# A change to a kernel

A Trainium2 kernel in raw Bass. Each change is traced through the code before it is run; then its result is given, and at the end why.

## The inputs

The reference program's inputs, by name, type and shape:

~~~text
L0_attn_x: float32 [4, 1024, 256]
L0_attn_time_decay: float32 [256]
L0_attn_time_first: float32 [256]
L0_attn_time_shift: float32 [1, 1, 256]
L0_attn_Wk: float32 [256, 256]
L0_attn_Wv: float32 [256, 256]
L0_attn_Wr: float32 [256, 256]
L0_attn_Wck: float32 [1024, 256]
L0_attn_Wcv: float32 [256, 1024]
L0_attn_Wcr: float32 [256, 256]
L0_attn_ln1_w: float32 [256]
L0_attn_ln1_b: float32 [256]
L0_attn_ln2_w: float32 [256]
L0_attn_ln2_b: float32 [256]
L0_ffn_We: float32 [8, 256, 256]
L0_ffn_be: float32 [8, 256]
L0_ffn_Wg: float32 [256, 8]
L0_ffn_bg: float32 [8]
~~~

## The kernel

This version passes the check below. Parts that the changes do not touch are left out, as marked.

~~~python
import concourse.bass as bass
from concourse import mybir
from contextlib import ExitStack
P = 128
B = 4
T = 1024
C = 256
KC = C // P
U = 512
TU = U // P
NU = B * T // U
E = 8
HID = 4 * C
HB = HID // P
Q = E // 2
EPS = 1e-5
KVR0 = 0
WG0 = KVR0 + KC * 3 * C
WE0 = WG0 + KC * E
WCK0 = WE0 + KC * E * C
WCR0 = WCK0 + KC * HID
WCV0 = WCR0 + KC * C
# ... lines 23 to 30 stand in the diff
    ALU, ACT = mybir.AluOpType, mybir.ActivationFunctionType
    x_u = x.rearrange("b (h t p) c -> (b h) p t c", h=T // U, p=P)
    out_u = out.rearrange("b (h t p) c -> (b h) p t c", h=T // U, p=P)
    with ExitStack() as ctx:
        def sb(name, shape, dt=f32):
            return ctx.enter_context(nc.sbuf_tensor(name, shape, dt))
        def sem(name):
            return ctx.enter_context(nc.semaphore(name))
        w_hi, w_lo = sb("w_hi", [P, WCV0], f32r), sb("w_lo", [P, WCV0], f32r)
        wcv_hi, wcv_lo = sb("wcv_hi", [P, WCOLS - WCV0], f32r), sb("wcv_lo", [P, WCOLS - WCV0], f32r)
        keep = sb("keep", [P, 2 * NU * TU * C])
        h2 = keep[:, 0:KC * NU * U].rearrange("p (k n) -> p k n", k=KC)
        z = keep[:, KC * NU * U:].rearrange("p (u n) -> p u n", u=NU)
        raw_a = keep[:, 0:KC * NU * U]
# ... lines 45 to 58 stand in the diff
        nrm2 = sb("nrm2", [P, TU * C])
        xnT_hi, xnT_lo = sb("xnT_hi", [P, KC, U], f32r), sb("xnT_lo", [P, KC, U], f32r)
        h = sb("h", [P, KC, U + 1])
        xx_hi, xx_lo = sb("xx_hi", [P, KC, U], f32r), sb("xx_lo", [P, KC, U], f32r)
        acc = sb("acc", [P, 2, TU * C])
        kg = sb("kg", [P, KC, U])
        vv = sb("vv", [P, KC, U])
        rr = sb("rr", [P, KC, U])
        ep = sb("ep", [P, 2, KC, U])
        sl = sb("sl", [P, KC, U + 1])
        mm = sb("mm", [P, KC, U + 1])
# ... lines 70 to 73 left out
        ve1, r1, nb1 = (sb(n, [P, 2, TU]) for n in ("ve1", "r1", "nb1"))
        half_neg = sb("half_neg", [P, 2, TU])
        ve3, r3, nb3 = (sb(n, [P, TU]) for n in ("ve3", "r3", "nb3"))
        lg, top = sb("lg", [P, TU, E]), sb("top", [P, TU, E])
# ... lines 78 to 89 stand in the diff
        kc_bank, rc_bank = bank[4:6], bank[2:4]
        out_bank = [bank[6:8], bank[0:2]]
        vec_loaded, be_loaded = sem("vec_loaded"), sem("be_loaded")
        w_loaded = [sem(f"w_loaded{i}") for i in range(5)]
        hi_split, lo_split = sem("hi_split"), sem("lo_split")
        ts_ready, consts_ready = sem("ts_ready"), sem("consts_ready")
# ... lines 96 to 117 stand in the diff
        m_ready, ep_clipped, s_ready, d_ready, aa_ready = (sem(n) for n in (
            "m_ready", "ep_clipped", "s_ready", "d_ready", "aa_ready"))
        wkv_own = sem("wkv_own")
        ln1_own, ve1_ready, nb1_ready = sem("ln1_own"), sem("ve1_ready"), sem("nb1_ready")
        h_first = sem("h_first")
        xxx_ready, xx_lo_ready = sem("xxx_ready"), sem("xx_lo_ready")
        g_ready, r1_ready, r3_ready = sem("g_ready"), sem("r1_ready"), sem("r3_ready")
        xn_ready, nrm_ready, z_ready = sem("xn_ready"), sem("nrm_ready"), sem("z_ready")
        a_ready = sem("a_ready")
        ep_own, ts_own = sem("ep_own"), sem("ts_own")
        v_used, y_own, y_ready = sem("v_used"), sem("y_own"), sem("y_ready")
# ... lines 129 to 148 left out
        def from_zero(eng, semaphore, value):
            if not isinstance(value, int) or value > 0:
                eng.wait_ge(semaphore, value)
        def stand_alone(eng, *waits):
            values = [n if isinstance(n, int) else eng.to_reg(n) for _, n in waits]
            eng.wait_ge(vec_loaded, 16)
            for (semaphore, _), n in zip(waits, values):
                from_zero(eng, semaphore, n)
# ... lines 157 to 162 left out
        xxx = nrm[:, :].rearrange("p (k n) -> p k n", k=KC)
        @block.sync
        def _(sp):
            sp.dma_start(xb[:, :].rearrange("p (t c) -> p t c", t=TU), x_u[0]).then_inc(x_loaded, 16)
            sp.dma_start(vec[:, :], vectors).then_inc(vec_loaded, 16)
# ... lines 168 to 174 stand in the diff
                sp.wait_ge(nrm_ready, u)
                sp.dma_start(xb[:, :].rearrange("p (t c) -> p t c", t=TU), x_u[u]).then_inc(x_loaded, 16)
            with sp.Fori(1, NU) as u:
                load_x(u)
            with sp.Fori(0, NU) as u:
                sp.wait_ge(out_ready, 2 * u + 2)
                sp.dma_start(out_u[u], z[:, u, :].rearrange("p (t c) -> p t c", t=TU)).then_inc(stored, 16)
            sp.wait_ge(stored, 16 * NU)
        @block.tensor
        def _(pe):
            mul = nc.tensor.matmul
            def wh(col, n=P):
                return w_hi[:, col:col + n]
            def wl(col, n=P):
                return w_lo[:, col:col + n]
# ... lines 190 to 199 stand in the diff
                    last.then_inc(hT_done, 1)
            def xn_transposes(u):
                pe.wait_ge(xn_ready, u + 1)
                for k in range(KC):
                    pe.wait_ge(kv_read, 4 * u + k + 1)
# ... lines 205 to 208 left out
            def project(u, ps, i):
                for k in range(KC):
                    col = KVR0 + k * 3 * C + i * P
                    mul(ps[:, :], wh(col), xx_hi[:, k, :], start=(k == 0), stop=False)
                    mul(ps[:, :], wh(col), xx_lo[:, k, :], start=False, stop=False)
                    last = mul(ps[:, :], wl(col), xx_hi[:, k, :], start=False, stop=(k == KC - 1))
                return last
            def project_kv(u, i):
# ... lines 217 to 260 stand in the diff
                            last = nc.tensor.transpose(ring[YT_F[i]][:, at:at + P],
                                                       ep[:, 0, k, t * P:(t + 1) * P], ident)
                    last.then_inc(yT_done, 1)
            def h2_transposes(u):
                pe.wait_ge(nrm2_ready, u + 1)
                for k in range(KC):
                    pe.wait_ge(x1_ready, 2 * u + k + 1)
                    for t in range(TU):
# ... lines 269 to 288 stand in the diff
                from_zero(pe, moe_added, 32 * u + max(2 * (f - 2), 0))
                ps = moe_bank[f % 3]
                ts = slice(t * P, (t + 1) * P)
                for k in range(KC):
                    col = WE0 + k * E * C + q * 2 * C
                    mul(ps[:, :], xnT_hi[:, k, ts], wh(col, 2 * C), start=(k == 0), stop=False)
                    mul(ps[:, :], xnT_hi[:, k, ts], wl(col, 2 * C), start=False, stop=False)
                    last = mul(ps[:, :], xnT_lo[:, k, ts], wh(col, 2 * C), start=False, stop=(k == KC - 1))
                last.then_inc(moe_done, 1)
# ... lines 298 to 321 stand in the diff
            for i in range(4):
                project_kv(0, i)
            step(0, first=True)
# ... lines 325 to 330 left out
            def hidden(u, par, j):
# ... lines 332 to 335 left out
                ps = kc_bank[j % 2]
                for k in range(KC):
                    col = WCK0 + k * HID + j * P
# ... lines 339 to 342 left out
            def receptance(u, par, i):
                from_zero(pe, rc_ready, 2 * u + i - 1)
                for t in (2 * i, 2 * i + 1):
                    ps = rc_bank[i][:, (t % 2) * C:(t % 2 + 1) * C]
                    ts = slice(t * P, (t + 1) * P)
                    for k in range(KC):
                        col = WCR0 + k * C
# ... lines 350 to 353 left out
            def values(u, par, j):
# ... lines 355 to 359 left out
                for t in range(TU):
                    ps = out_bank[par][t // 2][:, (t % 2) * C:(t % 2 + 1) * C]
                    ts = slice(t * P, (t + 1) * P)
                    col = slice(j * C, (j + 1) * C)
# ... lines 364 to 387 left out
        def _(act):
            act_fn = nc.scalar.activation
            def split_hi(i):
                act.wait_ge(w_loaded[i], 16)
                for hi, _, src in parts(*CHUNKS[i]):
                    act_fn(hi, src, ACT.Copy).then_inc(hi_split, 1)
            def h_read(u):
                act.wait_ge(h_first, u + 1)
                for k in range(KC):
                    act.wait_ge(hT_done, 2 * u + k + 1)
                    act_fn(h[:, k, 1:U + 1], ring[HT_F[k]][:, :], ACT.Identity,
                           bias=v(V_LN1B, k), scale=v(V_LN1W, k)).then_inc(h_ready, 1)
            def xx_split(u):
                act.wait_ge(xxx_ready, 2 * u + 2)
                from_zero(act, r_done, 2 * u)
                act_fn(xx_hi[:, :, :], xxx, ACT.Copy).then_inc(xx_hi_ready, 1)
            def xn_read(u):
# ... lines 405 to 436 stand in the diff
                act_fn(sl[:, :, 1:U + 1], sl[:, :, 1:U + 1], ACT.Ln).then_inc(ln_ready, 1)
            def exp_d(u):
                act.wait_ge(d_ready, u + 1)
                act_fn(ep[:, 0], kg[:, :, :], ACT.Exp).then_inc(ed_ready, 1)
                act_fn(ep[:, 1], kg[:, :, :], ACT.Exp, scale=-1.0).then_inc(ed_ready, 1)
            def sigmoid_d(u):
                act.wait_ge(aa_ready, 2 * u + 2)
                for k in range(KC):
                    act_fn(ep[:, 1, k, :], kg[:, k, :], ACT.Sigmoid, bias=v(V_U, k)).then_inc(sg_ready, 1)
            def h2_read(u):
                for k in range(KC):
                    act.wait_ge(h2T_done, 2 * u + k + 1)
                    act_fn(h2[:, k, u * U:(u + 1) * U] if isinstance(u, int) else h2[:, k, bass.ds(u * U, U)],
# ... lines 450 to 456 stand in the diff
                                  bias=nb3[:, t:t + 1], scale=r3[:, t:t + 1])
                last.then_inc(nrm2_ready, 1)
            def copy_xn(u):
                stand_alone(act, (xn_ready, u + 1))
                act_fn(z[:, u, :], xn[:, :], ACT.Copy).then_inc(z_copied, 1)
            def keep_x(u, par):
                act.wait_ge(x_loaded, 16 * (u + 1))
                from_zero(act, z_ready, u - 1)
                act_fn(acc[:, par, :], xb[:, :], ACT.Copy).then_inc(x_kept, 1)
# ... lines 466 to 505 stand in the diff
                step(2 * i + 1, 1)
                step(2 * i + 2, 0)
# ... lines 508 to 542 left out
        def _(dve):
            tt, ts_, stt = nc.vector.tensor_tensor, nc.vector.tensor_scalar, nc.vector.scalar_tensor_tensor
            scan = nc.vector.tensor_tensor_scan
            copy = nc.vector.tensor_copy
            def tile(buf, t, n=1):
                return buf[:, t * C:(t + n) * C]
            def split_lo(i):
                dve.wait_ge(hi_split, SPLIT[i])
                for hi, lo, src in parts(*CHUNKS[i]):
                    tt(lo, src, hi, ALU.subtract).then_inc(lo_split, 1)
            def ln1_stats(u):
                dve.wait_ge(x_loaded, 16 * (u + 1))
                for t in range(TU):
                    nc.vector.bn_stats(st1[:, t, :], tile(xb, t)).then_inc(ln1_own, 1)
            def ln1_variances(u):
                stand_alone(dve, (ln1_own, 8 * u + 4))
                for t in range(TU):
                    nc.vector.bn_aggr(mv1[:, t, :], st1[:, t, :]).then_inc(ln1_own, 1)
                dve.wait_ge(ln1_own, 8 * u + 8)
                ts_(ve1[:, 0, :], mv1[:, :, 1], EPS, None, ALU.add).then_inc(ve1_ready, 1)
                ts_(ve1[:, 1, :], mv1[:, :, 1], 1.0 + EPS, EPS * EPS, ALU.mult, ALU.add).then_inc(ve1_ready, 1)
# ... lines 564 to 567 left out
            def h_column(start):
                if start:
                    copy(h[:, :, 0], vec[:, V_TS:V_TS + KC]).then_inc(h_first, 1)
                else:
                    copy(h[:, :, 0], h[:, :, U]).then_inc(h_first, 1)
            def xxx_mix(u, next_starts, last=False):
                for k in range(KC):
                    dve.wait_ge(a_ready, 2 * u + k + 1)
                    stt(xxx[:, k, :], h[:, k, 0:U], tsd[:, 1, k:k + 1], xxx[:, k, :],
                        ALU.mult, ALU.add).then_inc(xxx_ready, 1)
# ... lines 578 to 595 stand in the diff
                dve.wait_ge(gates_own, 13 * u + 4)
                tt(dif[:, :], top[:, :, 0], top[:, :, 1], ALU.subtract).then_inc(dif_ready, 1)
                for t in range(TU):
                    nc.vector.max_index(idx[:, t, :], top[:, t, :], lg[:, t, :]).then_inc(gates_own, 1)
                dve.wait_ge(gates_own, 13 * u + 8)
                copy(idxf[:, :, :], idx[:, :, 0:2]).then_inc(gates_own, 1)
                dve.wait_ge(gates_own, 13 * u + 9)
# ... lines 603 to 625 stand in the diff
                a = tile(acc[:, par], t)
                stt(a, moe_bank[f % 3][:, n * C:(n + 1) * C], gate[:, t, 2 * q + n:2 * q + n + 1], a,
                    ALU.mult, ALU.add).then_inc(moe_added, 1)
            def add_experts(u, par, f):
                add_expert(u, par, f, 0)
                add_expert(u, par, f, 1)
            def add_y(u):
                dve.wait_ge(z_copied, u + 1)
                for i in range(2):
                    dve.wait_ge(yT_done, 2 * u + i + 1)
                    zi = z[:, u, 2 * i * C:2 * (i + 1) * C]
                    tt(zi, zi, ring[YT_F[i]][:, :], ALU.add).then_inc(x1_ready, 1)
            def ln2_stats(u):
# ... lines 639 to 644 stand in the diff
                dve.wait_ge(ln2_own, 8 * u + 8)
                ts_(ve3[:, :], mv2[:, :, 1], EPS, None, ALU.add).then_inc(ve3_ready, 1)
            def ln2_coefficients(u):
                dve.wait_ge(r3_ready, u + 1)
                stt(nb3[:, :], mv2[:, :, 0], -1.0, r3[:, :], ALU.mult, ALU.mult).then_inc(nb3_ready, 1)
            def wkv_max(u, start):
                from_zero(dve, g_ready, u)
                if start:
                    nc.vector.memset(mm[:, :, 0], 0.0).then_inc(wkv_own, 1)
                else:
                    copy(mm[:, :, 0], mm[:, :, U]).then_inc(wkv_own, 1)
                dve.wait_ge(wkv_own, 4 * u + 1)
                for k in range(KC):
                    dve.wait_ge(kv_read, 4 * u + k + 1)
                    scan(mm[:, k, 1:U + 1], kg[:, k, :], zero1[:, 0:1].to_broadcast([P, U]),
                         mm[:, k, 0:1], ALU.max, ALU.max).then_inc(m_ready, 1)
            def wkv_clip(u):
                dve.wait_ge(eg_ready, 2 * u + 2)
                ts_(ep[:, :, :, :], ep[:, :, :, :], 1.0, None, ALU.min).then_inc(ep_clipped, 1)
                dve.wait_ge(ep_clipped, u + 1)
            def wkv_carry(u, start):
                if start:
                    nc.vector.memset(sl[:, :, 0], 0.0).then_inc(wkv_own, 1)
                    nc.vector.memset(s_last[:, :], 1.0).then_inc(wkv_own, 1)
                else:
                    copy(sl[:, :, 0], sl[:, :, U]).then_inc(wkv_own, 2)
            def wkv_sum(u):
                dve.wait_ge(wkv_own, 4 * u + 3)
                for k in range(KC):
                    scan(sl[:, k, 1:U + 1], ep[:, 1, k, :], ep[:, 0, k, :], s_last[:, k:k + 1],
                         ALU.mult, ALU.add).then_inc(m_ready, 1)
                dve.wait_ge(m_ready, 4 * u + 4)
                copy(s_last[:, :], sl[:, :, U]).then_inc(s_ready, 1)
# ... lines 678 to 680 left out
            def wkv_clip_a(u, start):
# ... lines 682 to 686 left out
                else:
                    copy(aa[:, :, 0], aa[:, :, U]).then_inc(wkv_own, 1)
            def wkv_cv(u):
                dve.wait_ge(kv_read, 4 * u + 4)
                stt(ep[:, 0], ep[:, 0], 1.0, vv[:, :, :], ALU.min, ALU.mult).then_inc(ep_own, 1)
            def wkv_aa(u):
                dve.wait_ge(ep_own, 2 * u + 2)
                dve.wait_ge(wkv_own, 4 * u + 4)
                for k in range(KC):
# ... lines 696 to 754 stand in the diff
            ln1_variances(0)
            ts_row = vec[:, V_TS:V_TS + KC]
            ts_(tsd[:, 0, :], ts_row, 1.0, None, ALU.add).then_inc(ts_ready, 1)
            ts_(tsd[:, 1, :], ts_row, -1.0, None, ALU.mult).then_inc(ts_ready, 1)
            ts_(tsd[:, 2, :], ts_row, -1.0, 1.0, ALU.mult, ALU.add).then_inc(ts_ready, 1)
            h_column(True)
            ln1_coefficients(0)
            split_lo(0)
# ... lines 763 to 769 stand in the diff
            step(0, 0, True, first=True)
            with dve.Fori(0, (NU - 4) // 2) as i:
                step(2 * i + 1, 1, False)
                step(2 * i + 2, 0, True)
            step(NU - 3, 1, False)
            step(NU - 2, 0, True, second_last=True)
            step(NU - 1, 1, False, last=True)
            add_y(NU - 1)
            ln2_stats(NU - 1)
            ln2_coefficients(NU - 1)
            x2_hi, x2_lo = (xx_hi, xnT_hi), (xx_lo, xnT_lo)
            def x2_mix(u, half):
                dve.wait_ge(h2_ready, 2 * NU)
                from_zero(dve, x2_hi_ready, u)
                for k in range(KC):
                    ts_(xxx[:, k, :], h2[:, k, bass.ds(u * U, U)], tsd[:, 2, k:k + 1], None,
                        ALU.mult).then_inc(x2_own, 1)
# ... lines 787 to 830 left out
        def _(pool):
            tt, ts_ = nc.gpsimd.tensor_tensor, nc.gpsimd.tensor_scalar
            def tile(buf, t):
                return buf[:, t * C:(t + 1) * C]
# ... lines 835 to 842 left out
            def make_xn(u):
                stand_alone(pool, (xnT_done, 2 * u), (z_copied, u))
                for t in range(TU):
                    last = ts_(tile(xn, t), tile(xb, t), r1[:, 0, t:t + 1], nb1[:, 0, t:t + 1],
                               ALU.mult, ALU.add)
                last.then_inc(xn_ready, 1)
            def scale_h(u):
                for k in range(KC):
                    stand_alone(pool, (h_ready, 2 * u + k + 1), (hT_done, 2 * u + 2))
                    ts_(xxx[:, k, :], h[:, k, 1:U + 1], tsd[:, 0, k:k + 1], 0.0,
                        ALU.mult, ALU.add).then_inc(a_ready, 1)
            def make_g(u):
                pool.wait_ge(m_ready, 4 * u + 2)
# ... lines 856 to 868 stand in the diff
                pool.wait_ge(sg_ready, 2 * u + 2)
                tt(ep[:, 0], ep[:, 0], ep[:, 1], ALU.mult).then_inc(y_own, 1)
                pool.wait_ge(y_own, 2 * u + 1)
                tt(ep[:, 0], ep[:, 0], aa[:, :, 0:U], ALU.add).then_inc(y_own, 1)
# ... lines 873 to 894 stand in the diff
                step(2 * i + 2, 0)
            step(NU - 3, 1)
            step(NU - 2, 0, second_last=True)
# ... lines 898 to 906 left out
def kernel(**inputs):
# ... lines 908 to 917 left out
    kvr = np.concatenate([a["attn_Wk"].T, a["attn_Wv"].T, a["attn_Wr"].T], axis=1)
    we = a["ffn_We"].transpose(1, 0, 2).reshape(C, E * C)
    weights = np.concatenate([rows(w) for w in (
        kvr, a["ffn_Wg"], we, a["attn_Wck"].T, a["attn_Wcr"].T, a["attn_Wcv"].T)], axis=1)
# ... lines 922 to 929 stand in the diff
    nc = bacc.Bacc("TRN2", target_bir_lowering=False, num_devices=1, dynamic_dma_scratch_size=256)
    aps = [nc.dram_tensor(k, val.shape, mb.dt.float32, kind="ExternalInput").ap() for k, val in arrays.items()]
    aps.append(nc.dram_tensor(_OUT[0], _OUT[1], mb.dt.float32, kind="ExternalOutput").ap())
    rwkv_moe(nc, *aps)
    return run_bass_kernel_spmd(nc, [arrays], core_ids=[0]).results[0][_OUT[0]]
~~~

## The check

Each version is built for the chip and then run in the instruction-level simulator with its race detector on. The run must end, and the outputs must be finite and agree with the reference within bounds. A version can fail by a data race, a semaphore race, a deadlock, NaN or inf, wrong values, a read of memory that it has not written, or a refusal by the build. The simulator fills memory that was never written with NaN and refuses most reads of bytes that still belong to an earlier tile.

## Change 1, to the kernel above

~~~diff
--- before.py
+++ after.py
@@ -23,8 +23,9 @@
 WCOLS = WCV0 + HB * C
 V_LN1W, V_LN1B, V_LN2W, V_LN2B, V_TS, V_U = (KC * i for i in range(6))
 V_BG = 6 * KC
-V_IOTA = V_BG + TU * E
-V_ID = V_IOTA + TU * E
+V_BE_S, V_BE_G, V_GT_S, V_GT_G = (V_BG + 1 + i for i in range(4))
+V_IOTA = V_BG + 5
+V_ID = V_IOTA + E
 VCOLS = V_ID + P
 def rwkv_moe(nc, x, weights, vectors, be, out):
     f32, f32r, u32 = mybir.dt.float32, mybir.dt.float32r, mybir.dt.uint32
@@ -45,14 +46,15 @@
         RAW_A = KC * NU * U
         raw_b = keep[:, 2 * RAW_A - (WCOLS - RAW_A):2 * RAW_A]
         vec = sb("vec", [P, VCOLS])
-        be_sb = sb("be_sb", [E, C])
+        be3 = sb("be3", [3 * E, C], f32r)
+        gate3 = sb("gate3", [P, TU, 3 * E])
+        gate = gate3[:, :, 0:E]
         tsd = sb("tsd", [P, 3, KC])
         zero1 = sb("zero1", [P, 1])
         def v(col, kc=0):
             return vec[:, col + kc:col + kc + 1]
         ident = vec[:, V_ID:V_ID + P]
-        iota = vec[:, V_IOTA:V_IOTA + TU * E].rearrange("p (t e) -> p t e", t=TU)
-        bg = vec[:, V_BG:V_BG + TU * E].rearrange("p (t e) -> p t e", t=TU)
+        iota = vec[:, V_IOTA:V_IOTA + E].unsqueeze(1).to_broadcast([P, TU, E])
         xb = sb("xb", [P, TU * C])
         xn = sb("xn", [P, TU * C])
         nrm = sb("nrm", [P, TU * C])
@@ -78,12 +80,14 @@
         idx = sb("idx", [P, TU, E], u32)
         idxf = sb("idxf", [P, TU, 2])
         dif = sb("dif", [P, TU])
+        ex = sb("ex", [P, TU])
         tw = sb("tw", [P, 2, TU])
         hot = (lg, top)
-        gate = sb("gate", [P, TU, E])
-        gT = mm[0:E, 0, 0:U]
+        lgT = ep[0:E, 1, 0, :]
+        gT3 = xx_lo[0:3 * E, 1, :]
+        be_raw = nrm2[0:3 * E, 0:C]
         bank = [ctx.enter_context(nc.psum_tensor(f"bank{i}", [P, U], f32)) for i in range(8)]
-        XN_F, R_F, HT_F, YT_F, BIAS_F, H2_F, KV_F = (0, 1), (2, 5), (3, 4), (6, 7), (8, 9), (10, 11), range(12, 16)
+        XN_F, R_F, HT_F, YT_F, BIAS_F, H2_F, KV_F = (0, 1), (2, 3), (4, 5), (6, 7), (8, 9), (10, 11), range(12, 16)
         ring = [bank[f % 4] for f in range(16)]
         moe_bank = bank[4:7]
         logit_bank = gT_bank = bank[7]
@@ -96,22 +100,25 @@
         x_loaded = sem("x_loaded")
         hT_done, xnT_done = sem("hT_done"), sem("xnT_done")
         kv_done, r_done = sem("kv_done"), sem("r_done")
-        logits_done, gT_done = sem("logits_done"), sem("gT_done")
+        logits_done, logits_turned, gT_done = (sem(n) for n in (
+            "logits_done", "logits_turned", "gT_done"))
         bias_done = sem("bias_done")
         yT_done, h2T_done = sem("yT_done"), sem("h2T_done")
         moe_done = sem("moe_done")
         xnT_hi_ready, h_ready = sem("xnT_hi_ready"), sem("h_ready")
         kv_read, r_read = sem("kv_read"), sem("r_read")
-        tw_ready, gT_ready = sem("tw_ready"), sem("gT_ready")
+        lgT_ready, ex_ready, gT_ready = sem("lgT_ready"), sem("ex_ready"), sem("gT_ready")
+        be_hi_ready = sem("be_hi_ready")
         eg_ready, ln_ready, ed_ready, sg_ready = (sem(n) for n in (
             "eg_ready", "ln_ready", "ed_ready", "sg_ready"))
         xx_hi_ready = sem("xx_hi_ready")
         h2_ready = sem("h2_ready")
         nrm2_ready, z_copied, x_kept = sem("nrm2_ready"), sem("z_copied"), sem("x_kept")
         xnT_lo_ready = sem("xnT_lo_ready")
-        logits_read, dif_ready, gates_own, gates_ready = (sem(n) for n in (
-            "logits_read", "dif_ready", "gates_own", "gates_ready"))
-        acc_init = sem("acc_init")
+        logits_read, dif_ready, gates_own, gT_split, gates_ready = (sem(n) for n in (
+            "logits_read", "dif_ready", "gates_own", "gT_split", "gates_ready"))
+        tw_own, be_ready = sem("tw_own"), sem("be_ready")
+        acc_biased = sem("acc_biased")
         moe_added = sem("moe_added")
         x1_ready = sem("x1_ready")
         ln2_own, ve3_ready, nb3_ready = sem("ln2_own"), sem("ve3_ready"), sem("nb3_ready")
@@ -168,7 +175,8 @@
             for i, (a, b) in enumerate(CHUNKS):
                 sp.dma_start(raw(a, b), weights[:, a:b]).then_inc(w_loaded[i], 16)
                 if i == 0:
-                    sp.dma_start(be_sb[:, :], be).then_inc(be_loaded, 16)
+                    for n in range(3):
+                        sp.dma_start(be_raw[n * E:(n + 1) * E, :], be).then_inc(be_loaded, 16)
             def load_x(u):
                 sp.wait_ge(x_kept, u)
                 sp.wait_ge(xn_ready, u)
@@ -190,10 +198,7 @@
             def h_transposes(u):
                 pe.wait_ge(nrm_ready, u + 1)
                 for k in range(KC):
-                    if k == 0:
-                        from_zero(pe, kv_read, 4 * u)
-                    else:
-                        from_zero(pe, xnT_lo_ready, 2 * (u - 1) + 1)
+                    from_zero(pe, xnT_lo_ready, 2 * (u - 1) + k + 1)
                     for t in range(TU):
                         last = nc.tensor.transpose(ring[HT_F[k]][:, t * P:(t + 1) * P],
                                                    nrm[:, t * C + k * P:t * C + (k + 1) * P], ident)
@@ -217,44 +222,41 @@
                 if i == 0:
                     pe.wait_ge(xx_lo_ready, u + 1)
                     pe.wait_ge(xx_hi_ready, u + 1)
-                if isinstance(u, int) and u <= 1:
-                    pe.wait_ge(h_ready, 2)
-                    from_zero(pe, r_read, 2 * u)
-                if i < 2:
-                    from_zero(pe, acc_init, 2 * (u - 1) + i + 1)
+                if i < 2 and isinstance(u, int) and u == 0:
+                    pe.wait_ge(h_ready, i + 1)
+                elif i < 2:
+                    pe.wait_ge(acc_biased, 2 * (u - 1) + i + 1)
+                elif isinstance(u, int) and u <= 1:
+                    from_zero(pe, r_read, (i - 1) * u)
                 else:
-                    from_zero(pe, h2_ready, 2 * (u - 2) + i - 1)
+                    pe.wait_ge(h2_ready, 2 * (u - 2) + i - 1)
                 project(u, ring[KV_F[i]], i).then_inc(kv_done, 1)
             def project_r(u, i):
-                if i == 0:
-                    pe.wait_ge(kv_read, 4 * u + 3)
-                else:
-                    pe.wait_ge(xnT_lo_ready, 2 * u + 2)
+                pe.wait_ge(kv_read, 4 * u + 3 + i)
                 project(u, ring[R_F[i]], 4 + i).then_inc(r_done, 1)
             def logits(u):
                 pe.wait_ge(xnT_lo_ready, 2 * u + 2)
                 pe.wait_ge(xnT_hi_ready, 2 * u + 2)
-                from_zero(pe, gT_ready, u)
-                for t in range(TU):
-                    ps = logit_bank[:, t * E:(t + 1) * E]
-                    ts = slice(t * P, (t + 1) * P)
-                    for k in range(KC):
-                        col = WG0 + k * E
-                        mul(ps, xnT_hi[:, k, ts], wh(col, E), start=(k == 0), stop=False)
-                        mul(ps, xnT_hi[:, k, ts], wl(col, E), start=False, stop=False)
-                        last = mul(ps, xnT_lo[:, k, ts], wh(col, E), start=False, stop=(k == KC - 1))
+                from_zero(pe, gT_split, u)
+                for k in range(KC):
+                    col = WG0 + k * E
+                    mul(logit_bank[0:E, :], wh(col, E), xnT_hi[:, k, :], start=(k == 0), stop=False)
+                    mul(logit_bank[0:E, :], wl(col, E), xnT_hi[:, k, :], start=False, stop=False)
+                    last = mul(logit_bank[0:E, :], wh(col, E), xnT_lo[:, k, :], start=False, stop=(k == KC - 1))
                 last.then_inc(logits_done, 1)
+            def logit_transposes(u):
+                stand_alone(pe, (lgT_ready, u + 1))
+                for t in range(TU):
+                    last = nc.tensor.transpose(logit_bank[:, t * E:(t + 1) * E],
+                                               lgT[:, t * P:(t + 1) * P], ident[0:E, 0:E])
+                last.then_inc(logits_turned, 1)
             def y_transposes(u):
                 pe.wait_ge(y_ready, u + 1)
                 for i in range(2):
                     if isinstance(u, int) and u == NU - 1:
-                        pe.wait_ge(h2_ready, 2 * u)
-                    elif i == 0:
-                        pe.wait_ge(r_read, 2 * (u + 1) + 1)
-                    elif not (isinstance(u, int) and u == NU - 2):
-                        pe.wait_ge(h_ready, 2 * (u + 2) + 1)
+                        pe.wait_ge(h2_ready, 2 * (u - 1) + i + 1)
                     else:
-                        pe.wait_ge(kv_read, 4 * NU)
+                        pe.wait_ge(r_read, 2 * (u + 1) + i + 1)
                     for t in (2 * i, 2 * i + 1):
                         for k in range(KC):
                             at = (t % 2) * C + k * P
@@ -269,20 +271,19 @@
                         last = nc.tensor.transpose(ring[H2_F[k]][:, t * P:(t + 1) * P],
                                                    nrm2[:, t * C + k * P:t * C + (k + 1) * P], ident)
                     last.then_inc(h2T_done, 1)
+            def gate_transposes(u):
+                pe.wait_ge(gates_ready, u + 1)
+                for t in range(TU):
+                    last = nc.tensor.transpose(gT_bank[0:3 * E, t * P:(t + 1) * P], gate3[:, t, :], ident)
+                last.then_inc(gT_done, 1)
             def gate_bias(u, last=False):
-                pe.wait_ge(gates_ready, u + 1)
-                for t in range(TU):
-                    mm_last = nc.tensor.transpose(gT_bank[0:E, t * P:(t + 1) * P], gate[:, t, :], ident)
-                mm_last.then_inc(gT_done, 1)
-                pe.wait_ge(gT_ready, u + 1)
-                for i in range(2):
-                    if i == 1:
-                        pe.wait_ge(r_read, 2 * u + 2)
-                    elif not last:
-                        pe.wait_ge(h_ready, 2 * (u + 1) + 2)
-                    for t in (2 * i, 2 * i + 1):
+                pe.wait_ge(gT_split, u + 1)
+                for i, tiles in enumerate(((2, 3), (0, 1))):
+                    if not last:
+                        pe.wait_ge(h_ready, 2 * (u + 1) + i + 1)
+                    for t in tiles:
                         mm_last = mul(ring[BIAS_F[i]][:, (t % 2) * C:(t % 2 + 1) * C],
-                                   gT[:, t * P:(t + 1) * P], be_sb[:, :], start=True, stop=True)
+                                      gT3[:, t * P:(t + 1) * P], be3[:, :], start=True, stop=True)
                     mm_last.then_inc(bias_done, 1)
             def experts(u, f):
                 t, q = f // Q, f % Q
@@ -298,24 +299,29 @@
             def step(u, first=False, last=False):
                 xn_transposes(u)
                 project_r(u, 0)
+                project_r(u, 1)
+                logits(u)
                 if not last:
                     h_transposes(u + 1)
-                logits(u)
-                project_r(u, 1)
                 if not first:
                     y_transposes(u - 1)
-                gate_bias(u, last)
                 if first:
                     pe.wait_ge(hi_split, SPLIT[2])
                     pe.wait_ge(lo_split, SPLIT[2])
+                    pe.wait_ge(be_ready, 1)
                 for f in range(TU * Q):
                     if f in (9, 11, 13, 15) and not last:
                         project_kv(u + 1, (f - 9) // 2)
                     experts(u, f)
-                    if f == 4 and not first:
+                    if f == 0:
+                        logit_transposes(u)
+                    if f == 2:
+                        gate_transposes(u)
+                    if f == 3:
+                        gate_bias(u, last)
+                    if f == 8 and not first:
                         h2_transposes(u - 1)
             pe.wait_ge(vec_loaded, 16)
-            pe.wait_ge(be_loaded, 16)
             h_transposes(0)
             pe.wait_ge(hi_split, SPLIT[0])
             pe.wait_ge(lo_split, SPLIT[0])
@@ -405,32 +411,34 @@
                 for k in range(KC):
                     act.wait_ge(xnT_done, 2 * u + k + 1)
                     act_fn(xnT_hi[:, k, :], ring[XN_F[k]][:, :], ACT.Copy).then_inc(xnT_hi_ready, 1)
-            def kv_out(u):
-                for i in range(4):
-                    act.wait_ge(kv_done, 4 * u + i + 1)
-                    if i == 0:
-                        from_zero(act, sg_ready, 2 * u)
-                    if i == 2:
-                        from_zero(act, v_used, u)
-                    act_fn((kg, vv)[i // 2][:, i % 2, :], ring[KV_F[i]][:, :],
-                           ACT.Copy).then_inc(kv_read, 1)
+            def kv_out(u, i):
+                act.wait_ge(kv_done, 4 * u + i + 1)
+                if i == 0:
+                    from_zero(act, sg_ready, 2 * u)
+                if i == 2:
+                    from_zero(act, v_used, u)
+                act_fn((kg, vv)[i // 2][:, i % 2, :], ring[KV_F[i]][:, :], ACT.Copy).then_inc(kv_read, 1)
             def r_out(u, i):
                 act.wait_ge(r_done, 2 * u + i + 1)
                 from_zero(act, y_ready, u)
                 act_fn(rr[:, i, :], ring[R_F[i]][:, :], ACT.Sigmoid).then_inc(r_read, 1)
-            def top_weights(u):
+            def lgT_read(u):
+                act.wait_ge(logits_done, u + 1)
+                from_zero(act, y_ready, u)
+                act_fn(lgT, logit_bank[0:E, :], ACT.Identity, bias=vec[0:E, V_BG:V_BG + 1]).then_inc(lgT_ready, 1)
+            def top_exp(u):
                 act.wait_ge(dif_ready, u + 1)
-                act_fn(tw[:, 0, :], dif[:, :], ACT.Sigmoid).then_inc(tw_ready, 1)
-                act_fn(tw[:, 1, :], dif[:, :], ACT.Sigmoid, scale=-1.0).then_inc(tw_ready, 1)
+                act_fn(ex[:, :], dif[:, :], ACT.Exp, scale=-1.0).then_inc(ex_ready, 1)
             def gT_read(u):
                 act.wait_ge(gT_done, u + 1)
-                act.wait_ge(g_ready, u + 1)
-                act_fn(gT, gT_bank[0:E, :], ACT.Copy).then_inc(gT_ready, 1)
+                act.wait_ge(r_done, 2 * u + 2)
+                act_fn(gT3, gT_bank[0:3 * E, :], ACT.Identity, bias=0.0,
+                       scale=vec[0:3 * E, V_GT_G:V_GT_G + 1]).then_inc(gT_ready, 1)
             def exp_g(u):
-                nc.scalar.preload_act_table_set("natural_log_exp_and_others")
                 act.wait_ge(g_ready, u + 1)
                 from_zero(act, yT_done, 2 * u)
                 act_fn(ep[:, 0], kg[:, :, :], ACT.Exp).then_inc(eg_ready, 1)
+                act.wait_ge(logits_turned, u + 1)
                 act_fn(ep[:, 1], kg[:, :, :], ACT.Exp, scale=-1.0).then_inc(eg_ready, 1)
             def ln_s(u):
                 act.wait_ge(s_ready, u + 1)
@@ -450,7 +458,6 @@
                            ring[H2_F[k]][:, :], ACT.Identity,
                            bias=v(V_LN2B, k), scale=v(V_LN2W, k)).then_inc(h2_ready, 1)
             def ln2_norm(u):
-                from_zero(act, h2T_done, 2 * u)
                 stand_alone(act, (nb3_ready, u + 1))
                 for t in range(TU):
                     last = act_fn(nrm2[:, t * C:(t + 1) * C], z[:, u, t * C:(t + 1) * C], ACT.Identity,
@@ -466,40 +473,47 @@
             def step(u, par, first=False, last=False):
                 xn_read(u)
                 r_out(u, 0)
+                r_out(u, 1)
+                nc.scalar.preload_act_table_set("natural_log_exp_and_others")
+                lgT_read(u)
                 if not last:
                     h_read(u + 1)
-                top_weights(u)
-                r_out(u, 1)
-                gT_read(u)
                 if first:
-                    split_hi(1)
                     split_hi(2)
                 exp_g(u)
+                top_exp(u)
+                gT_read(u)
                 if not last:
                     xx_split(u + 1)
                 if first:
                     split_hi(3)
                     split_hi(4)
+                ln_s(u)
                 if not first:
                     ln2_norm(u - 1)
-                ln_s(u)
                 if not last:
                     copy_xn(u + 1)
+                exp_d(u)
+                if not last:
+                    keep_x(u + 1, 1 - par)
                 if not first:
                     h2_read(u - 1)
-                exp_d(u)
-                if not last:
-                    keep_x(u + 1, 1 - par)
                 sigmoid_d(u)
                 if not last:
-                    kv_out(u + 1)
+                    for i in range(4):
+                        kv_out(u + 1, i)
             act.wait_ge(vec_loaded, 16)
             keep_x(0, 0)
             split_hi(0)
             h_read(0)
             xx_split(0)
+            split_hi(1)
+            act.wait_ge(be_loaded, 3 * 16)
+            act_fn(be3[:, :], be_raw, ACT.Identity, bias=0.0,
+                   scale=vec[0:3 * E, V_BE_G:V_BE_G + 1]).then_inc(be_hi_ready, 1)
             copy_xn(0)
-            kv_out(0)
+            for i in range(4):
+                kv_out(0, i)
             step(0, 0, first=True)
             act.wait_ge(lo_split, SPLIT[4])
             with act.Fori(0, (NU - 2) // 2) as i:
@@ -578,18 +592,15 @@
                 if not last:
                     dve.wait_ge(xxx_ready, 2 * u + 2)
                     h_column(next_starts)
-            def xx_low(u):
-                dve.wait_ge(xx_hi_ready, u + 1)
-                tt(xx_lo[:, :, :], xxx, xx_hi[:, :, :], ALU.subtract).then_inc(xx_lo_ready, 1)
             def xn_low(u):
                 for k in range(KC):
                     dve.wait_ge(xnT_hi_ready, 2 * u + k + 1)
                     tt(xnT_lo[:, k, :], ring[XN_F[k]][:, :], xnT_hi[:, k, :],
                        ALU.subtract).then_inc(xnT_lo_ready, 1)
-            def gates(u):
-                dve.wait_ge(logits_done, u + 1)
-                tt(lg[:, :, :], logit_bank[:, 0:TU * E].rearrange("p (t e) -> p t e", t=TU), bg,
-                   ALU.add).then_inc(logits_read, 1)
+            def choose_experts(u):
+                dve.wait_ge(logits_turned, u + 1)
+                copy(lg[:, :, :], logit_bank[:, 0:TU * E].rearrange("p (t e) -> p t e", t=TU)).then_inc(
+                    logits_read, 1)
                 stand_alone(dve, (logits_read, u + 1))
                 for t in range(TU):
                     nc.vector.max(top[:, t, :], lg[:, t, :]).then_inc(gates_own, 1)
@@ -603,23 +614,40 @@
                 for n in range(2):
                     tt(hot[n][:, :, :], iota, idxf[:, :, n:n + 1].to_broadcast([P, TU, E]),
                        ALU.is_equal).then_inc(gates_own, 1)
+            def weigh_experts(u):
+                dve.wait_ge(ex_ready, u + 1)
+                ts_(tw[:, 0, :], ex[:, :], 1.0, None, ALU.add).then_inc(tw_own, 1)
+                dve.wait_ge(tw_own, 3 * u + 1)
+                nc.vector.reciprocal(tw[:, 0, :], tw[:, 0, :]).then_inc(tw_own, 1)
+                dve.wait_ge(tw_own, 3 * u + 2)
+                tt(tw[:, 1, :], ex[:, :], tw[:, 0, :], ALU.mult).then_inc(tw_own, 1)
+                dve.wait_ge(tw_own, 3 * u + 3)
                 dve.wait_ge(gates_own, 13 * u + 11)
-                dve.wait_ge(tw_ready, 2 * u + 2)
                 for n in range(2):
                     tt(hot[n][:, :, :], hot[n][:, :, :], tw[:, n, :].unsqueeze(2).to_broadcast([P, TU, E]),
                        ALU.mult).then_inc(gates_own, 1)
                 dve.wait_ge(gates_own, 13 * u + 13)
-                tt(gate[:, :, :], hot[0][:, :, :], hot[1][:, :, :], ALU.add).then_inc(gates_ready, 1)
-            def start_acc(u, par):
+                from_zero(dve, gT_done, u)
+                tt(gate3[:, :, :].rearrange("p t (s e) -> p t s e", s=3),
+                   hot[0][:, :, :].unsqueeze(2).to_broadcast([P, TU, 3, E]),
+                   hot[1][:, :, :].unsqueeze(2).to_broadcast([P, TU, 3, E]), ALU.add).then_inc(gates_ready, 1)
+            def split_gates(u):
+                dve.wait_ge(gT_ready, u + 1)
+                stt(gT3, gT_bank[0:3 * E, :], vec[0:3 * E, V_GT_S:V_GT_S + 1], gT3,
+                    ALU.mult, ALU.add).then_inc(gT_split, 1)
+            def add_bias(u, par, i):
+                dve.wait_ge(bias_done, 2 * u + i + 1)
                 dve.wait_ge(x_kept, u + 1)
-                for i in range(2):
-                    dve.wait_ge(bias_done, 2 * u + i + 1)
-                    a = tile(acc[:, par], 2 * i, 2)
-                    tt(a, a, ring[BIAS_F[i]][:, :], ALU.add).then_inc(acc_init, 1)
+                if i == 1:
+                    dve.wait_ge(moe_added, 32 * u + 16)
+                a = acc[:, par, 2 * (1 - i) * C:2 * (2 - i) * C]
+                tt(a, a, ring[BIAS_F[i]][:, :], ALU.add).then_inc(acc_biased, 1)
             def add_expert(u, par, f, n):
                 t, q = f // Q, f % Q
                 if f == 0 and n == 0:
-                    dve.wait_ge(acc_init, 2 * u + 2)
+                    dve.wait_ge(x_kept, u + 1)
+                if f == TU * Q // 2 and n == 0:
+                    dve.wait_ge(acc_biased, 2 * u + 1)
                 if n == 0:
                     dve.wait_ge(moe_done, TU * Q * u + f + 1)
                 dve.wait_ge(moe_added, 32 * u + 2 * f + n)
@@ -639,6 +667,7 @@
                 stand_alone(dve, (x1_ready, 2 * u + 2))
                 for t in range(TU):
                     nc.vector.bn_stats(st2[:, t, :], z[:, u, t * C:(t + 1) * C]).then_inc(ln2_own, 1)
+            def ln2_variances(u):
                 stand_alone(dve, (ln2_own, 8 * u + 4))
                 for t in range(TU):
                     nc.vector.bn_aggr(mv2[:, t, :], st2[:, t, :]).then_inc(ln2_own, 1)
@@ -696,59 +725,75 @@
                     scan(aa[:, k, 1:U + 1], ep[:, 1, k, :], ep[:, 0, k, :], aa[:, k, 0:1],
                          ALU.mult, ALU.add).then_inc(aa_ready, 1)
             def step(u, par, start, first=False, last=False, second_last=False):
-                wkv_max(u, start)
                 xn_low(u)
-                gates(u)
+                wkv_carry(u, start)
                 if first:
                     split_lo(1)
+                    split_lo(2)
+                    dve.wait_ge(be_hi_ready, 1)
+                    stt(be3[:, :], be_raw, vec[0:3 * E, V_BE_S:V_BE_S + 1], be3[:, :],
+                        ALU.mult, ALU.add).then_inc(be_ready, 1)
                 else:
                     add_y(u - 1)
-                if not last:
-                    xxx_mix(u + 1, next_starts=start, last=second_last)
+                choose_experts(u)
                 if not first:
                     ln2_stats(u - 1)
-                if first:
-                    split_lo(2)
-                start_acc(u, par)
+                weigh_experts(u)
+                dve.wait_ge(gates_ready, u + 1)
                 add_expert(u, par, 0, 0)
-                wkv_carry(u, start)
-                wkv_clip(u)
                 add_expert(u, par, 0, 1)
                 if not first:
+                    ln2_variances(u - 1)
+                add_expert(u, par, 1, 0)
+                split_gates(u)
+                add_expert(u, par, 1, 1)
+                wkv_clip(u)
+                if not last:
+                    xxx_mix(u + 1, next_starts=start, last=second_last)
+                add_expert(u, par, 2, 0)
+                wkv_sum(u)
+                add_expert(u, par, 2, 1)
+                if not first:
                     ln2_coefficients(u - 1)
-                if not last:
-                    xx_low(u + 1)
-                add_expert(u, par, 1, 0)
-                wkv_sum(u)
-                add_expert(u, par, 1, 1)
-                add_experts(u, par, 2)
                 add_experts(u, par, 3)
+                add_expert(u, par, 4, 0)
+                add_bias(u, par, 0)
+                add_expert(u, par, 4, 1)
+                add_expert(u, par, 5, 0)
                 wkv_d(u)
-                add_experts(u, par, 4)
-                add_expert(u, par, 5, 0)
+                add_expert(u, par, 5, 1)
+                add_experts(u, par, 6)
+                add_expert(u, par, 7, 0)
                 wkv_clip_a(u, start)
-                add_expert(u, par, 5, 1)
+                add_expert(u, par, 7, 1)
                 wkv_cv(u)
-                add_experts(u, par, 6)
+                add_expert(u, par, 8, 0)
                 wkv_aa(u)
-                for f in (7, 8, 9, 10, 11):
-                    add_experts(u, par, f)
+                add_expert(u, par, 8, 1)
+                add_expert(u, par, 9, 0)
+                add_bias(u, par, 1)
+                add_expert(u, par, 9, 1)
+                add_experts(u, par, 10)
                 if first:
                     split_lo(3)
                     split_lo(4)
+                add_expert(u, par, 11, 0)
+                if not last and not second_last:
+                    ln1_stats(u + 2)
+                add_expert(u, par, 11, 1)
                 add_expert(u, par, 12, 0)
                 if not last and not second_last:
-                    ln1_stats(u + 2)
+                    ln1_variances(u + 2)
                 add_expert(u, par, 12, 1)
                 add_expert(u, par, 13, 0)
-                if not last and not second_last:
-                    ln1_variances(u + 2)
+                if not last:
+                    wkv_max(u + 1, not start and not first)
                 add_expert(u, par, 13, 1)
-                add_experts(u, par, 14)
-                add_expert(u, par, 15, 0)
+                add_expert(u, par, 14, 0)
                 if not last and not second_last:
                     ln1_coefficients(u + 2)
-                add_expert(u, par, 15, 1)
+                add_expert(u, par, 14, 1)
+                add_experts(u, par, 15)
             nc.vector.memset(zero1[:, :], 0.0).then_inc(ts_own, 1)
             nc.vector.memset(half_neg[:, :, :], -0.5).then_inc(consts_ready, 1)
             ln1_stats(0)
@@ -763,7 +808,7 @@
             dve.wait_ge(ts_ready, 3)
             dve.wait_ge(ts_own, 1)
             xxx_mix(0, next_starts=False)
-            xx_low(0)
+            wkv_max(0, True)
             ln1_stats(1)
             ln1_variances(1)
             ln1_coefficients(1)
@@ -856,13 +901,16 @@
                 tt(kg[:, :, :], kg[:, :, :], mm[:, :, 0:U], ALU.subtract).then_inc(g_ready, 1)
             def ln2_rstd(u):
                 pool.wait_ge(ve3_ready, u + 1)
-                from_zero(pool, nrm2_ready, u)
                 tt(r3[:, :], ve3[:, :], half_neg[:, 0, :], ALU.pow).then_inc(r3_ready, 1)
             def add_acc(u, par):
                 pool.wait_ge(nrm2_ready, u + 1)
                 pool.wait_ge(moe_added, 32 * (u + 1))
                 tt(z[:, u, :], z[:, u, :], acc[:, par, :], ALU.add).then_inc(z_ready, 1)
-            def finish_wkv(u):
+            def xx_low(u):
+                pool.wait_ge(xx_hi_ready, u + 1)
+                from_zero(pool, bias_done, 2 * u)
+                tt(xx_lo[:, :, :], xxx, xx_hi[:, :, :], ALU.subtract).then_inc(xx_lo_ready, 1)
+            def finish_wkv(u, between=None):
                 pool.wait_ge(aa_ready, 2 * u + 2)
                 tt(ep[:, 0], vv[:, :, :], aa[:, :, 0:U], ALU.subtract).then_inc(v_used, 1)
                 pool.wait_ge(v_used, u + 1)
@@ -873,22 +921,28 @@
                 pool.wait_ge(y_own, 2 * u + 2)
                 tt(ep[:, 0], ep[:, 0], rr[:, :, :], ALU.mult).then_inc(y_ready, 1)
             def step(u, par, first=False, last=False, second_last=False):
-                make_g(u)
-                if not last:
+                if not last:
+                    make_xn(u + 1)
                     scale_h(u + 1)
-                    make_xn(u + 1)
                 if not first:
                     ln2_rstd(u - 1)
+                if not last:
+                    xx_low(u + 1)
+                if not first:
                     add_acc(u - 1, 1 - par)
                 finish_wkv(u)
                 if not last and not second_last:
                     ln1_norm(u + 2)
+                if not last:
+                    make_g(u + 1)
             pool.wait_ge(consts_ready, 1)
             ln1_norm(0)
             make_xn(0)
             pool.wait_ge(ts_ready, 3)
             scale_h(0)
+            xx_low(0)
             ln1_norm(1)
+            make_g(0)
             step(0, 0, first=True)
             with pool.Fori(0, (NU - 4) // 2) as i:
                 step(2 * i + 1, 1)
@@ -922,8 +976,9 @@
     vectors = np.concatenate(
         [column(a["attn_" + n]) for n in ("ln1_w", "ln1_b", "ln2_w", "ln2_b")]
         + [column(a["attn_time_shift"]), column(a["attn_time_first"]),
-           np.broadcast_to(np.tile(a["ffn_bg"], TU), (P, TU * E)),
-           np.broadcast_to(np.tile(np.arange(E, dtype=np.float32), TU), (P, TU * E)),
+           np.pad(a["ffn_bg"].reshape(E, 1), ((0, P - E), (0, 0))),
+           np.repeat(np.float32([[0, 1, 0, 1], [0, 1, 1, -1], [1, -1, 0, 1], [0, 0, 0, 0]]), (E, E, E, P - 3 * E), axis=0),
+           np.broadcast_to(np.arange(E, dtype=np.float32), (P, E)),
            np.eye(P, dtype=np.float32)], axis=1)
     arrays = {"x": a["attn_x"], "weights": weights, "vectors": vectors, "be": a["ffn_be"]}
     arrays = {k: np.ascontiguousarray(val) for k, val in arrays.items()}
~~~

### Trace

1. Hunks in order:
   - Constants: `V_BG` shrinks to one column; four split-mask columns and an untiled iota follow.
   - Buffers: `be3` and `gate3` (3E wide), `ex`; views `lgT` in `ep`, `gT3` in `xx_lo`, `be_raw` in `nrm2`. Ring frames of R and HT swap.
   - Semaphores: `logits_turned`, `lgT_ready`, `ex_ready`, `gT_split`, `be_hi_ready`, `tw_own`, `be_ready`, `acc_biased`.
   - SP: three `be` DMAs.
   - PE: new ring waits, turned logits, gate transposes, late bias.
   - ACT: `lgT_read`, `top_exp`, scaled `gT_read`, new order; `h2T_done` wait removed.
   - DVE: weights from `ex`, `split_gates`, `add_bias`; `wkv_max` moves one step ahead.
   - Pool: takes `xx_low`; `nrm2_ready` wait removed; `make_g` moves ahead.
   - Host: new vector columns.

2. Columns. KC=2, so `V_BG`=12, masks 13 to 16, iota 17, ident 25, VCOLS 153. The host concatenates 12+1+4+8+128=153, and the repeat gives 8+8+8+104=128 rows. The orders agree.

3. Are the split values right?
   - Group 0: `be3` = hi(be), `gT3` = hi(g).
   - Group 1: BE_S=0, BE_G=1 gives hi(be); GT_G=-1, GT_S=1 gives g-hi(g).
   - Group 2: BE_G=-1, BE_S=1 gives be-hi(be); the gate gives hi(g).
   - The K=24 product sums three terms and drops only lo·lo. For the weights, `ex`=exp(-dif), 1/(1+ex) and ex/(1+ex) equal the two sigmoids.

4. Space, since the total is close.
   - Weights 65664+16384, `keep` 65536: 147584.
   - `vec` 612, `be3` 1024, `gate3` 384, `tsd` and `zero1` 28: 149632.
   - xb, xn, nrm, nrm2 16384; xnT 8192; h 4104; xx 8192; acc 8192; kg, vv, rr 12288; ep 8192; sl and mm 8208: 223384.
   - `aa` of [P,KC,U+1], inferred from its use, 4104: 227488. Small tensors are about 920: 228408. Rounding to 32 bytes adds about 264, scratch 256: about 228930 against 229376.
   - Lines 70 to 73 are not printed, so this is an estimate. Growth over the passing version is about 96 rounded bytes (-192 vec, +256 gate, +32 ex). It appears to fit.

5. Ring banks. XN uses 0,1; R 2,3; HT 0,1; YT 2,3; BIAS 0,1; H2 2,3; KV 0 to 3.
   - XN(u) waits `kv_read, 4 * u + k + 1`. R waits 4u+3+i, the reads of KV frames 2,3.
   - HT(u+1) waits `xnT_lo_ready` 2u+k+1, the last XN reader, itself behind the ACT read.
   - YT(u-1) waits `r_read` 2u+i+1. For u'=7 it waits `h2_ready` 13,14, and H2(6) was the last user.
   - BIAS(u) waits `h_ready` 2u+3+i; in the last step XN's read was awaited in `logits`.
   - H2 waits `x1_ready`. KV i<2 waits `acc_biased` 2u'+i-1, which matches its bank.
   - KV i=2,3 for u'=1 waits `r_read` 1,2; for u'=5 `h2_ready` 7,8, which is H2(3), made in step 4. All tenants are awaited.

6. Bank 7 has five accesses. `logits(u)` waits `gT_split` u. ACT reads, then `logit_transposes` waits `lgT_ready`. DVE copies, then `gate_transposes` waits `gates_ready`. ACT reads at `gT_done`, and DVE reads at `gT_ready`. Bank collisions count reads against reads, and this chain keeps ACT and DVE apart too. Each group starts after the previous one closed, so the bits are harmless.

7. `lgT` in `ep[0:8,1,0]`: could it be written over live data? `from_zero(act, y_ready, u)` puts it after Pool's last product of u-1. PE reads it, and the second exp waits `logits_turned`. The transpose operands are [8,128] with an 8x8 identity, output [128,8]: legal.

8. `gT3` in `xx_lo`. ACT writes after `r_done` 2u+2, the last project of u. Pool's `xx_low(u+1)` waits `bias_done` 2u+2. The reading matmuls lie between them, through `gT_split`. Both `gT3` and `be3` are written as f32r, so the matmul operand types agree.

9. `be_raw` in `nrm2`. Three DMAs share one semaphore, but the wait is the full 48, so no partial count misleads. DVE reads after `be_hi_ready`; the first `ln2_norm(0)` waits `nb3_ready`, which DVE issues later. Raw chunks in `keep` remain safe: `h2_read(0)` follows `act.wait_ge(lo_split, SPLIT[4])`, and `raw_b` lies in z[5] to z[7], which are written later.

10. Removed waits. `ln2_norm(u)` overwrites `nrm2`: ACT's `h2_read(u-1)` in the step before already waited `h2T_done` 2u. `ln2_rstd(u)` overwrites `r3`: Pool's `add_acc(u-1)` in the step before waited `nrm2_ready` u. `nb3` is covered through `r3_ready`. The removed waits were redundant in this order.

11. `acc`. `add_bias` i=0 covers tiles 2,3 and i=1 tiles 0,1, as in `((2, 3), (0, 1))`. Tiles 0,1 need experts 0 to 7: `moe_added` 32u+16. Expert 8 waits `acc_biased` 2u+1. Does Pool's `add_acc` see bias 1? It waits 32(u+1), raised by DVE instructions behind that add; the Trainium skill's PSUM page calls VectorE's queue strict FIFO, and those updates fire at completion.

12. Semaphore counts for the moved scan. Step u adds carry 2 and clip_a 1 to `wkv_own`, reaching 4u+4, then `wkv_max(u+1)` gives 4u+5, as awaited. `m_ready`: 2 after max(0), 4 after sum(0), 6 after max(1); `make_g(1)` wants 6. Start flags: u=0 passes False to 1, u=1 passes True to 2, u=2 False to 3. `mm` is rewritten only after `g_ready` u+1.

13. Deadlock in step 0. PE logits, HT(1), then expert 0 waits splits 1,2 and `be_ready`. ACT's splits precede `exp_g`, and DVE's splits precede `choose_experts`. Then come `logits_turned`, `dif_ready`, `ex_ready`, `gates_ready`. Experts 1,2 need no additions. The gate transposes free `gT_read`, then `split_gates`, then `gate_bias` after expert 3, whose need is `moe_added` 2, already met by expert 0.

14. A middle step, u=3. `xxx_mix(4)` needs Pool's `scale_h(4)`, which stands second in its step, behind `make_xn(4)`. `xx_low(4)` needs `xx_split` and `bias_done` 8, both ahead of ACT's `ln2_norm(2)`. `ln2_coefficients(2)` needs Pool's `ln2_rstd(2)`, issued before `xx_low(4)`. `wkv_max(4)` at expert 13 needs KV projects at 9 and 11 and ACT through `sigmoid_d(3)`; those need `wkv_aa` at 8 and H2 at 8. `keep_x(4)` needs `z_ready` 3, from `add_acc(2)`. No cycle appears. In the last step the guards drop the u+1 work.

15. The preamble: `wkv_max(0)` waits `kv_read` 2. ACT reaches it after chunk 1, the `be` copy and `xn_ready` 1, none of which needs later DVE work. Pool issues `xx_low(0)` before `ln1_norm(1)`, so PE can project.

16. Operands. The `gate3` add has three free dims per side (4,3,8, with a zero step on inputs), within the three-dimensional patterns that the Trainium skill's scalar-operand page names, taken as free dims. `split_gates` has one PSUM tensor, and all operands start at partition 0. Pool's new subtract is SBUF only. `ln1_norm`'s own waits are in unprinted lines; Pool issues it behind `xx_low`, on the same partitions.

17. No fault was found. The riskiest new access is `gT3` inside `xx_lo`, closed by `from_zero(pool, bias_done, 2 * u)` and `act.wait_ge(r_done, 2 * u + 2)`. Remaining doubt lies in the tight space and the unprinted lines. The forecast is a pass.

Verdict before the run: it passes the check (chance of passing: 82 in 100).

### Result

The version deadlocked.

~~~text
DeadlockException: Deadlock detected!
simulate(): machine quiescent with 25 timeline(s) still parked — deadlock:
  core 0 I-2122: parked on SemWait { wait: SyncWait { sync_type: semaphore, id: 153, ant_name: Some("nb3_ready"), wait_mode: sem_ge_imm, wait_value: Some(8), wait_reg: None }, receive_overhead_ns: 8 }
  core 0 I-4183: parked on SemWait { wait: SyncWait { sync_type: semaphore, id: 168, ant_name: Some("r3_ready"), wait_mode: sem_ge_imm, wait_value: Some(8), wait_reg: None }, receive_overhead_ns: 7 }
[cut]
~~~

## Trying a fix

The two printed waits, the rest being cut, want `nb3_ready` 8 and `r3_ready` 8. Both are the values of u = NU-1 = 7: ACT's `ln2_norm(7)` waits for the first, and DVE's `ln2_coefficients(7)`, which would raise it, waits for the second. Pool's `ln2_rstd(7)` raises `r3_ready` only after `ve3_ready` 8. The change cut `ln2_stats` in two with `def ln2_variances(u):`, moving the aggregates and both `ve3` steps out. The steps call it for u-1, so `ve3_ready` stops at 7. The printed DVE tail still calls only `ln2_stats(NU - 1)` and `ln2_coefficients(NU - 1)`. A repair has to supply the missing variances between those two calls; merging the functions again would undo the interleaving. No other printed call shows the same slip.

~~~diff
--- before.py
+++ after.py
@@ -822,4 +822,5 @@
             add_y(NU - 1)
             ln2_stats(NU - 1)
+            ln2_variances(NU - 1)
             ln2_coefficients(NU - 1)
             x2_hi, x2_lo = (xx_hi, xnT_hi), (xx_lo, xnT_lo)
~~~

The added call waits for `ln2_own` 60, which `ln2_stats(7)` supplies after the 56 increments of earlier steps, and raises `ve3_ready` to 8. Pool, DVE and ACT can then go on in turn. No buffer, semaphore or space total changes. The remaining risk is the second phase, which the deadlock hid: it reuses `nrm`, `xx_lo` and the banks whose last users changed, and many of its lines are left out. Chance of passing: 88 in 100.

The patched version passed the check.

The run confirms the cause: with the call added, the program ends with right values, which also clears the second phase that the forecast feared (not run on a chip). The patch cures the fault and gives up nothing of the change. "both `ve3` steps" is wrong: one instruction writes `ve3`, beside a wait on `ln2_own`. The calls of `ln2_rstd(7)` and `ln2_norm(7)` stand in left-out lines, so these two links were likely, not shown.

## Why change 1 failed

The rule comes from the code: a wait needs an increment that some instruction issues. Before the change, the call of `ln2_stats` in DVE's tail carried the aggregates and the increment with it, so no second call was needed. The hang guide in the Trainium skill names unsatisfiable semaphore waits as a cause of hangs, so a chip would hang as well (not run).

The trace in hindsight. No step visited the fault. Step 1 listed the DVE changes without the new header in the middle of `ln2_stats`. Step 12 counted `wkv_own` and `m_ready` but not `ve3_ready`. Step 14 closed with "In the last step the guards drop the u+1 work": it treated the final `step` as the end and never walked DVE's printed tail. Its "No cycle appears" was also too narrow a test, because here an increment is simply missing.

Counting the increments of `ve3_ready` on the printed lines would have shown the gap. Step 17's "No fault was found" falls with this. Step 6 miscounts, without effect on the result: it says that bank 7 has five accesses, but the ones it goes on to list are seven, three writes by PE, two reads by ACT and two by DVE. The removed waits of step 10 and the buffer and bank checks are not contradicted by the patched version, which keeps those lines.

To carry over. When a change splits a helper in two, list every call of the old name, including those before and after the loops, and recount each semaphore whose increment moved, up to the last value awaited.
